# A change to a kernel

A Trainium2 kernel in raw Bass. Each change is traced through the code before it is run; then its result is given, and at the end why.

## The inputs

From the reference program:

~~~python
kernel_name = 'mk_macaron_d1_jaxref_r8_82bf64'
_drawn_inputs = setup_inputs
def setup_inputs(seed: int=0):
    np.random.seed(seed)
    _w = jnp.asarray
    def _L0_attn_setup():
        import jax, jax.numpy as jnp
        import numpy as np
        GAMMA = 0.96875
        H = 128
        B = 4
        L = 256
        key = jax.random.key(seed)
        k0, k1, k2, k3, k4 = jax.random.split(key, 5)
        x = jax.random.normal(k0, (B, L, H), dtype=jnp.float32)
        weight_q = jax.random.normal(k1, (H, H), dtype=jnp.float32) / H
        weight_k = jax.random.normal(k2, (H, H), dtype=jnp.float32) / H
        weight_v = jax.random.normal(k3, (H, H), dtype=jnp.float32) / H
        theta = jax.random.normal(k4, (H,), dtype=jnp.float32) / H
        return {'x': x, 'weight_q': weight_q, 'weight_k': weight_k, 'weight_v': weight_v, 'theta': theta}
    _L0_attn_in = _L0_attn_setup()
    def _L0_ffn_setup():
        import jax, jax.numpy as jnp
        import numpy as np
        B, S, D, H, E, F, K = (2, 128, 128, 16, 8, 512, 2)
        EPS = 1e-05
        def _layernorm(x, g, b):
            mu = jnp.mean(x, axis=-1, keepdims=True)
            var = jnp.mean(jnp.square(x - mu), axis=-1, keepdims=True)
            return (x - mu) * jax.lax.rsqrt(var + EPS) * g + b
        key = jax.random.key(seed)
        ks = jax.random.split(key, 12)
        w = lambda k, shape: jax.random.normal(k, shape, dtype=jnp.float32) * 0.02
        return {'x': jax.random.normal(ks[0], (B, S, D), dtype=jnp.float32), 'ln1_g': jnp.ones((D,), jnp.float32), 'ln1_b': jnp.zeros((D,), jnp.float32), 'ln2_g': jnp.ones((D,), jnp.float32), 'ln2_b': jnp.zeros((D,), jnp.float32), 'Wq': w(ks[1], (D, D)), 'Wk': w(ks[2], (D, D)), 'Wv': w(ks[3], (D, D)), 'Wo': w(ks[4], (D, D)), 'Wg': w(ks[5], (D, E)), 'W1': w(ks[6], (E, D, F)), 'b1': jnp.zeros((E, F), jnp.float32), 'W2': w(ks[7], (E, F, D)), 'b2': jnp.zeros((E, D), jnp.float32)}
    _L0_ffn_in = _L0_ffn_setup()
    _d = {'L0_attn_x': _L0_attn_in['x'], 'L0_attn_weight_q': _L0_attn_in['weight_q'], 'L0_attn_weight_k': _L0_attn_in['weight_k'], 'L0_attn_weight_v': _L0_attn_in['weight_v'], 'L0_attn_theta': _L0_attn_in['theta'], 'L0_ffn_ln1_g': _L0_ffn_in['ln1_g'], 'L0_ffn_ln1_b': _L0_ffn_in['ln1_b'], 'L0_ffn_ln2_g': _L0_ffn_in['ln2_g'], 'L0_ffn_ln2_b': _L0_ffn_in['ln2_b'], 'L0_ffn_Wq': _L0_ffn_in['Wq'], 'L0_ffn_Wk': _L0_ffn_in['Wk'], 'L0_ffn_Wv': _L0_ffn_in['Wv'], 'L0_ffn_Wo': _L0_ffn_in['Wo'], 'L0_ffn_Wg': _L0_ffn_in['Wg'], 'L0_ffn_W1': _L0_ffn_in['W1'], 'L0_ffn_b1': _L0_ffn_in['b1'], 'L0_ffn_W2': _L0_ffn_in['W2'], 'L0_ffn_b2': _L0_ffn_in['b2']}
    _x0 = _d['L0_attn_x']
    _d['L0_attn_x'] = jax.random.normal(jax.random.fold_in(jax.random.key(seed), 1), (4, 1024, 128), dtype=_x0.dtype)
    del _x0
    return _d
def setup_inputs(seed=0):
    import zlib
    import numpy as np
    out = dict(_drawn_inputs(seed))
    spreads = {'L0_ffn_ln1_g': (1.0, 0.6),
     'L0_ffn_ln1_b': (0.0, 0.8),
     'L0_ffn_ln2_g': (1.0, 0.6),
     'L0_ffn_ln2_b': (0.0, 0.737),
     'L0_ffn_b1': (0.0, 0.799),
     'L0_ffn_b2': (0.0, 0.444)}
    factors = {'L0_ffn_Wq': 8.0, 'L0_ffn_Wk': 8.0, 'L0_ffn_Wv': 8.0, 'L0_ffn_Wo': 8.0, 'L0_ffn_W1': 3.011}
    for name, (base, spread) in spreads.items():
        noise = np.random.default_rng([zlib.crc32(name.encode()), seed]).standard_normal(out[name].shape)
        drawn = base * np.exp(spread * noise) if base else spread * noise
        out[name] = jnp.asarray(drawn.astype(out[name].dtype))
    for name, factor in factors.items():
        out[name] = (out[name] * factor).astype(out[name].dtype)
    return out
~~~

## The kernel

This version passes the check below. Parts that the changes do not touch are left out, as marked.

~~~python
from contextlib import ExitStack
import concourse.bass as bass
from concourse import mybir
ALU = mybir.AluOpType
ACT = mybir.ActivationFunctionType
F32 = mybir.dt.float32
I32 = mybir.dt.int32
BF16 = mybir.dt.bfloat16
AX = mybir.AxisListType
P = 128
D = 128
BATCH, SEQ = 4, 1024
TOK = BATCH * SEQ
TILES = TOK // P
CHUNKS = TILES // 4
HEADS, DH = 16, 8
GH = 4
GROUPS = BATCH * HEADS // GH
PAIRS = GH // 2
KT = SEQ // P
ROWS = 64
EXPERTS, FF = 8, 512
FB = FF // P
BLOCKS = EXPERTS * FB
X_LOADS = 4
SLOTS = 256
# ... lines 27 to 34 stand in the diff
Q_PARTS = (0, 0, 1, 1, 0, 2)
K_PARTS = (0, 1, 0, 1, 2, 0)
MAX_ROW = 8 * len(Q_PARTS)
SCORE_ROWS = MAX_ROW + 3
C_IDENT, C_MASK, C_ROW, C_COL, C_RANK = 0, 128, 256, 384, 385
C_EARLIER = C_RANK + EXPERTS
C_BASE = C_EARLIER + P
C_STEPS = C_BASE + EXPERTS
# ... lines 43 to 49 stand in the diff
LOADS = 2 * 2 * len(Q_PARTS)
def chunk_of(g):
    if g >= 0 and g // 4 < BATCH - 1 and g % 4 < 2:
        return 2 * (g // 4 + 1) + g % 4
# ... lines 54 to 75 left out
    order = []
    for layer in range(2):
# ... lines 78 to 91 left out
    order = []
    for layer in range(2):
# ... lines 94 to 111 left out
class Chain:
    def __init__(self, eng, sem, apart=None):
        self.eng, self.sem, self.n, self.base, self.apart = eng, sem, 0, 0, apart
    def link(self, ins):
        self.mark(ins)
        self.need()
    def mark(self, ins):
        self.n += 1
        ins.then_inc(self.sem, 1)
    def need(self):
        self.eng.wait_ge(self.sem, self.base + self.n)
# ... lines 123 to 131 left out
def macaron(nc, x_in, small_in, w, out):
    with ExitStack() as ctx:
        def sb(name, shape, dt=F32):
            return ctx.enter_context(nc.sbuf_tensor(name, shape, dt))
        def sem(name):
            return ctx.enter_context(nc.semaphore(name))
        x = sb("x", [P, TILES * D])
        qkv = sb("qkv", [P, 3 * TILES * D])
        cx = qkv[:, 0:TILES * D]
        small = sb("small", [P, sum(w for _, w in SMALL)])
        at = dict(zip([name for name, _ in SMALL], [sum(w for _, w in SMALL[:i]) for i in range(len(SMALL))]))
        part = {name: small[:, at[name]:at[name] + w] for name, w in SMALL}
        wqkv_sb, wo_sb, wg_sb, rw_sb, tab = (part[n] for n in ("wqkv", "wo", "wg", "rw", "table"))
        cols = part["cols"]
        ident_b = sb("ident_b", [P, P], BF16)
        st = sb("st", [P, TILES * 6])
        mean = sb("mean", [P, TILES])
        var = sb("var", [P, TILES])
        rstd = sb("rstd", [P, TILES])
        rstd2 = sb("rstd2", [P, TILES])
        shift = sb("shift", [P, TILES])
        sd = sb("sd", [P, TILES])
        ta = sb("ta", [P, TILES])
# ... lines 155 to 161 stand in the diff
        var2 = sb("var2", [P, 4])
        inverse_root = sb("inverse_root", [P, 4])
        gate = sb("gate", [P, 10, KT, EXPERTS])
        gs = sb("gs", [P, 10, KT])
        pos = sb("pos", [P, KT, EXPERTS])
# ... lines 167 to 183 stand in the diff
                return phase.enter_context(nc.sbuf_tensor(name, shape, dt))
            pbuf = at_("pbuf", [P, 3, GH, 512])
            ks = [at_(f"ks{i}", [P, PAIRS, SEQ], BF16) for i in range(3)]
            qs = [at_(f"qs{i}", [P, PAIRS, SEQ], BF16) for i in range(3)]
            vst = [at_(f"vst{i}", [P, KT, GH, 32]) for i in range(2)]
            ct = at_("ct", [P, 512])
            ah = [at_(f"ah{i}", [P, 512])[:, :] for i in range(2)]
            nmax = at_("nmax", [P, 2, 2, 16])
            negm = at_("negm", [P, 2, 16])
            negr = at_("negr", [P, 2, 16])
            nm = at_("nm", [P, 2, P], BF16)
            nmt = at_("nmt", [P, 2, P], BF16)
# ... lines 196 to 201 stand in the diff
            rzt, rq, rk, rqd, rv, rkd = ([at_(f"{n}{i}", [P, 512]) for i in range(2)]
                                         for n in ("rzt", "rq", "rk", "rqd", "rv", "rkd"))
            ram = at_("ram", [P, 512])
        v_sb = qkv[:, 4096:6144].rearrange("p (b t n) -> p b t n", b=2, t=KT)
        part_sb = [qkv[:, 6144 + 1536 * i:7680 + 1536 * i].bitcast(BF16).rearrange("p (a n) -> p a n", a=3)
                   for i in range(2)]
# ... lines 208 to 216 stand in the diff
        ident = tab[:, C_IDENT:C_IDENT + P]
        x_loaded = [sem(f"x_loaded{i}") for i in range(X_LOADS)]
        small_loaded = sem("small_loaded")
        consts_done, theta_z, theta_e = sem("consts_done"), sem("theta_z"), sem("theta_e")
        stats_done, var_ready, sd_ready, norm_ready = (sem("stats_done"), sem("var_ready"),
                                                       sem("sd_ready"), sem("norm_ready"))
        dve_seq, pool_seq = sem("dve_seq"), sem("pool_seq")
        az_ready = sem("az_ready")
        stacks_clear, vst_ready = sem("stacks_clear"), sem("vst_ready")
        s_filled, s_taken = sem("s_filled"), sem("s_taken")
        max_filled, max_taken = sem("max_filled"), sem("max_taken")
        pv_done, ct_ready = sem("pv_done"), sem("ct_ready")
        split_done = [sem("k_split"), sem("q_split")]
        part_written = sem("part_written")
        stack_loaded = [sem(f"stack_loaded{i}") for i in range(3)]
        neg_ready, nm_ready, nm_written = sem("neg_ready"), sem("nm_ready"), sem("nm_written")
        nm_stacked = [sem(f"nm_stacked{i}") for i in range(2)]
        x2_ready, x_halved, ln_ready, zn2_ready = (sem("x2_ready"), sem("x_halved"), sem("ln_ready"),
                                                   sem("zn2_ready"))
# ... lines 236 to 249 stand in the diff
            sem("rkv_done"), sem("rq_ready"), sem("rk_ready"))
        rkd_ready, rv_ready, rqd_ready, ra_done, ram_ready, ro_done, rst_done, rx_done, state_ready = (
            sem("rkd_ready"), sem("rv_ready"), sem("rqd_ready"), sem("ra_done"), sem("ram_ready"),
            sem("ro_done"), sem("rst_done"), sem("rx_done"), sem("state_ready"))
        stored = sem("stored")
        block = ctx.enter_context(nc.Block())
# ... lines 256 to 262 left out
        def _(sp):
            width = TILES * D // X_LOADS
            for i in range(X_LOADS):
                cut = slice(i * width, (i + 1) * width)
                sp.dma_start(x[:, cut], x_in[:, cut]).then_inc(x_loaded[i], 16)
            sp.dma_start(small[:, :], small_in).then_inc(small_loaded, 16)
            def write_parts(layer, c):
                b, half = c // 2, c % 2
                for a in range(2):
                    sp.wait_ge(split_done[a], layer * CHUNKS + c + 1)
                    sp.dma_start(part_dram[layer, b, a].rearrange("i p n -> p i n")[:, :, half * 512:half * 512 + 512],
                                 part_sb[a][:, :, half * 512:half * 512 + 512]).then_inc(part_written, 16)
            def load_stacks(layer, g):
                G, b, gi = layer * GROUPS + g, g // 4, g % 4
                sp.wait_ge(part_written, 32 * (layer * CHUNKS + 2 * b + 2))
                if g == 0:
                    sp.wait_ge(stacks_clear, layer + 1)
                if g >= 3:
                    sp.wait_ge(s_filled, S_SLOT[layer, "s", g - 3, 15, 3] + 1)
                for a, stack, order in ((0, ks[G % 3], K_PARTS), (1, qs[G % 3], Q_PARTS)):
                    for hb in range(2):
                        for j, part in enumerate(order):
# ... lines 285 to 287 left out
                            sp.dma_start(stack[row:row + 8, :, :], src[hb]).then_inc(stack_loaded[G % 3], 16)
            def stack_max(layer, g, half):
                G = layer * GROUPS + g
                sp.wait_ge(s_taken, S_SLOT[layer, "nm", g, half] + 1)
                if G:
                    sp.wait_ge(nm_stacked[half], 32 * G)
                sp.dma_start(nm_dram[half], nmt[0:48, half, :]).then_inc(nm_written, 16)
                sp.wait_ge(nm_written, 16 * (2 * G + half + 1))
# ... lines 296 to 300 left out
            def attend(layer):
# ... lines 302 to 304 left out
                for g in range(-1, GROUPS):
# ... lines 306 to 308 left out
                        stack_max(layer, g, 1)
                    if chunk_of(g) is not None:
                        write_parts(layer, chunk_of(g))
# ... lines 312 to 318 stand in the diff
                for i in pieces:
                    sp.dma_start(rows_dram.rearrange("(p a) d -> p (a d)", p=P)[:, i * CLEAR:(i + 1) * CLEAR],
                                 wt[0][:, 0:CLEAR]).then_inc(rows_clear, 16)
            def mix(layer):
                first = layer * MOE_TILES
                sp.wait_ge(list_ready, layer + 1)
                def row_of(i):
# ... lines 326 to 353 stand in the diff
            for c in range(KT):
                sp.wait_ge(x_final, TILES + BATCH * (c + 1))
                sp.dma_start(out.rearrange("p (b n) -> p b n", b=BATCH)[:, :, c * D:(c + 1) * D],
                             x[:, :].rearrange("p (b n) -> p b n", b=BATCH)[:, :, c * D:(c + 1) * D]
                             ).then_inc(stored, 16)
            sp.wait_ge(stored, 16 * KT)
        @block.gpsimd
        def _(pool):
# ... lines 362 to 364 left out
            def constant_parts():
# ... lines 366 to 374 left out
                pool.nop(nofuse=True).then_inc(stacks_clear, 1)
# ... lines 376 to 403 left out
            def split_chunk(layer, c):
                for a, name in ((0, "k"), (1, "q")):
                    pool.wait_ge(s_taken, S_SLOT[layer, name, c] + 1)
                    pool.wait_ge(part_written, 32 * (layer * CHUNKS + c // 2 * 2))
                    parts(pool, chain, left, a, c % 2).then_inc(split_done[a], 1)
            def residual(layer, c):
# ... lines 410 to 416 left out
                pool.tensor_tensor(x2, x2, wo_out, ALU.add).then_inc(x2_ready, 1)
                pool.wait_ge(x2_ready, n + 1)
                chain.link(pool.tensor_scalar(wo_out, x2, 0.5, None, ALU.mult))
                xs = x[:, c * 512:(c + 1) * 512]
                pool.tensor_tensor(xs, xs, wo_out, ALU.add).then_inc(x_halved, 1)
            def norm2(layer, c):
                n, b = layer * CHUNKS + c, c // 2
                pool.wait_ge(ln_ready, n + 1)
                chain.link(pool.tensor_scalar(var2[:, :], mv2[:, :, 1], EPS, None, ALU.add))
                chain.link(pool.tensor_tensor(rs2[:, :], var2[:, :], inverse_root[:, :], ALU.pow))
# ... lines 427 to 436 stand in the diff
                    pool.wait_ge(s_filled, S_SLOT[layer, "pre", b - 1] + 1)
                chain.link(pool.tensor_copy(before[:, 0, :], carry[:, :]))
                for t in range(1, KT):
                    chain.link(pool.tensor_tensor(before[:, t, :], before[:, t - 1, :], gate[:, 8, t - 1, :],
                                                  ALU.add))
                pool.tensor_tensor(carry[:, :], before[:, KT - 1, :], gate[:, 8, KT - 1, :],
# ... lines 443 to 466 stand in the diff
                pool.memset(carry[:, :], 0.0)
                for g in range(-1, GROUPS):
                    b, gi = mixed_batch(g), g % 4
# ... lines 470 to 494 left out
            def retain():
                def one(c, u):
                    pool.wait_ge(rq_ready, c + 1)
                    pool.tensor_tensor(rqd[u].rearrange("p (b t) -> p b t", b=BATCH),
                                       rq[u].rearrange("p (b t) -> p b t", b=BATCH),
                                       tab[:, C_ROW:C_ROW + P].unsqueeze(1).broadcast_to([P, BATCH, P]),
                                       ALU.mult).then_inc(rqd_ready, 1)
# ... lines 502 to 506 left out
            pool.memset(ones[:, :], 1.0)
            pool.memset(wt[0][:, :], 0.0)
            chain.link(pool.memset(inverse_root[:, :], -0.5))
# ... lines 510 to 516 stand in the diff
        def _(act):
            def std(n):
                act.wait_ge(var_ready, n)
                act.activation(sd[:, :], ta[:, :], ACT.Sqrt).then_inc(sd_ready, 1)
            def normed(layer, c):
                for j in range(4):
                    t = c * 4 + j
                    last = act.activation(az[c][:, j * D:(j + 1) * D], x[:, t * D:(t + 1) * D], ACT.Identity,
                                          scale=rstd2[:, t:t + 1], bias=shift[:, t:t + 1])
                last.then_inc(az_ready, 1)
            def aside(layer, job):
# ... lines 528 to 531 left out
                if what == "turn":
                    act.activation(ah[job[1] % 2], bank, ACT.Identity, scale=cols[:, 0:1],
                                   bias=cols[:, 1:2]).then_inc(s_taken, 1)
                elif what in ("k", "q"):
                    a, c = "kq".index(what), job[1]
                    if layer or c:
                        act.wait_ge(split_done[a], layer * CHUNKS + c)
# ... lines 539 to 547 left out
                elif what == "wo":
                    if layer or job[1]:
                        act.wait_ge(x_halved, layer * CHUNKS + job[1])
                    act.activation(wo_out, bank, ACT.Copy).then_inc(s_taken, 1)
                elif what == "zt":
                    act.activation(mtf[job[1] % 2], bank, ACT.Identity, scale=cols[:, 2:3], bias=cols[:, 3:4]).then_inc(s_taken, 1)
                elif what == "lg":
                    b, half = job[1] // 2, job[1] % 2
                    if layer * BATCH + b:
                        act.wait_ge(lm_ready, layer * BATCH + b)
# ... lines 558 to 563 left out
                elif what == "cnt":
                    act.activation(counts[:, :], bank[:, 0:EXPERTS], ACT.Copy).then_inc(s_taken, 1)
# ... lines 566 to 586 left out
            def attend(layer):
# ... lines 588 to 609 left out
                for job in TAIL:
                    if job[0] == "pre":
                        expo(layer, BATCH - 1)
                    aside(layer, job)
            def expo(layer, b):
                act.wait_ge(lm_ready, layer * BATCH + b + 1)
                act.activation(gate[:, 2, :, :], gate[:, 1, :, :], ACT.Exp).then_inc(ex_ready, 1)
# ... lines 617 to 630 stand in the diff
                act.activation(cols[:, 6:7], cols[:, 5:6], ACT.Exp).then_inc(theta_e, 1)
                std(3)
                act.wait_ge(norm_ready, 2)
                act.wait_ge(theta_e, 2)
                def normed_x(c, u, first):
                    if not first:
                        act.wait_ge(rz_turned, c - 1)
                    for b in range(BATCH):
# ... lines 639 to 642 left out
                def operands(c, u, first):
# ... lines 644 to 650 left out
                    act.activation(rkd[u].rearrange("p (b d) -> p b d", b=BATCH),
                                   ps[:, 2:4, :].rearrange("p a (b n) -> p (a b) n", b=2)[:, :, D:2 * D],
                                   ACT.Copy, scale=tab[:, C_COL:C_COL + 1]).then_inc(rkd_ready, 1)
# ... lines 654 to 673 left out
        def _(dve):
            chain = Chain(dve, dve_seq)
            def tile_stats(t):
                dve.bn_stats(st[:, bass.ds(t * 6, 6)], x[:, bass.ds(t * D, D)]).then_inc(stats_done, 1)
            def stats(n):
                dve.wait_ge(stats_done, TILES * (n + 1))
# ... lines 680 to 688 left out
                dve.tensor_scalar(ta[:, :], var[:, :], EPS, None, ALU.add).then_inc(var_ready, 1)
            def project(layer):
# ... lines 691 to 696 left out
                if layer == 0:
                    dve.wait_ge(small_loaded, 16)
                    dve.tensor_copy(ident_b[:, :], ident).then_inc(consts_done, 1)
# ... lines 700 to 703 left out
                dve.tensor_scalar(ta[:, :], tb[:, :], EPS, None, ALU.add).then_inc(var_ready, 1)
# ... lines 705 to 707 left out
                dve.scalar_tensor_tensor(out=shift[:, :], in0=mean[:, :], scalar=-1.0, in1=rstd2[:, :],
                                         op0=ALU.mult, op1=ALU.mult).then_inc(norm_ready, 1)
# ... lines 710 to 713 left out
            def context(layer, g, half):
# ... lines 715 to 721 left out
                dve.tensor_tensor(dst[:, :, g % 4 * 32:g % 4 * 32 + 32].rearrange("p t (h n) -> p t h n", h=GH),
                                  src[:, :, :, 0:DH], rd.unsqueeze(3).broadcast_to([P, 4, GH, DH]),
                                  ALU.mult).then_inc(max_taken, 1)
# ... lines 725 to 785 left out
            def ln2_stats(layer, c):
                dve.wait_ge(x2_ready, layer * CHUNKS + c + 1)
# ... lines 788 to 790 left out
            def ln2_mean(layer, c):
                chain.need()
                if layer or c:
                    dve.wait_ge(zn2_ready, layer * CHUNKS + c)
# ... lines 795 to 797 left out
            def gate_step(layer, b, k):
# ... lines 799 to 849 left out
                elif k == 16:
                    chain.need()
                    dve.tensor_tensor(gate[:, 8], gate[:, 4], gate[:, 6], ALU.add).then_inc(chosen, 1)
                    return
                elif k == 17:
                    link = dve.tensor_tensor(gs[:, 6, :], gs[:, 2, :], gs[:, 4, :], ALU.add)
                elif k == 18:
                    chain.need()
# ... lines 858 to 864 stand in the diff
                    link = dve.tensor_tensor(gate[:, 9], pos[:, :, :], base, ALU.add)
                elif k in (22, 24):
                    chain.need()
                    link = dve.tensor_tensor(gate[:, 7], gate[:, 4 if k == 22 else 6], gate[:, 9], ALU.mult)
                elif k in (23, 25):
                    chain.need()
                    link = dve.tensor_reduce(place[:, :, (k - 23) // 2], gate[:, 7], AX.X, ALU.add)
                else:
                    chain.need()
                    dve.tensor_copy(idx[:, b * KT:(b + 1) * KT, :], place[:, :, :]).then_inc(placed, 1)
# ... lines 875 to 877 left out
            def list_tiles(layer):
# ... lines 879 to 885 left out
                first = tab[0:1, C_FIRST:C_FIRST + m]
# ... lines 887 to 907 left out
                dve.tensor_copy(listed[:, 1, :], row).then_inc(list_ready, 1)
            def mix(layer):
                first = layer * MOE_TILES
                def take_turned(i):
                    n = first + i
                    dve.wait_ge(mx_turned, n + 1)
                    if n >= 2:
                        dve.wait_ge(h_filled, 2 * n - 2)
                    dve.tensor_scalar(mx[n % 2][:, :], ps[:, 6 + n % 2, 0:SLOTS], cols[:, 2:3], cols[:, 3:4],
                                      ALU.mult, ALU.add).then_inc(mx_ready, 1)
# ... lines 918 to 951 stand in the diff
                        tile_stats(t)
            def retain():
                chain.link(dve.tensor_scalar(cols[:, 5:6], cols[:, 4:5], 0.0, None, ALU.mult))
# ... lines 955 to 958 left out
                dve.scalar_tensor_tensor(out=shift[:, :], in0=mean[:, :], scalar=-1.0, in1=rstd[:, :],
                                         op0=ALU.mult, op1=ALU.mult).then_inc(norm_ready, 1)
                dve.wait_ge(theta_e, 1)
                dve.tensor_tensor(cols[:, 7:8], cols[:, 6:7], cols[:, 6:7], ALU.mult).then_inc(theta_e, 1)
# ... lines 963 to 971 left out
                def result(c):
                    dve.wait_ge(ro_done, c + 1)
                    xs = x[:, :].rearrange(b4, b=BATCH)[:, :, bass.ds(c * D, D)]
                    dve.tensor_tensor(xs, ps[:, 5, :].rearrange(b4, b=BATCH), xs, ALU.add).then_inc(rx_done, 1)
# ... lines 976 to 980 left out
                def step(c, u, first=False, last=False):
# ... lines 982 to 986 left out
                    dve.tensor_tensor(ram.rearrange(b4, b=BATCH), ps[:, 4, :].rearrange(b4, b=BATCH),
                                      tab[:, C_MASK:C_MASK + P].unsqueeze(1).broadcast_to([P, BATCH, P]),
                                      ALU.mult).then_inc(ram_ready, 1)
# ... lines 990 to 1014 left out
        def _(pe):
            mm = pe.matmul
# ... lines 1017 to 1030 left out
            def aside(layer, job):
                what = job[0]
                if what == "turn":
                    c = job[1]
                    pe.wait_ge(az_ready, layer * CHUNKS + c + 1)
                    bank = s_slot(layer, *job)
                    turn4(bank, az[c % 2]).then_inc(s_filled, 1)
                elif what in ("k", "q"):
                    c, first = job[1], D * "qk".index(what)
# ... lines 1040 to 1055 left out
                elif what == "wo":
                    pe.wait_ge(s_taken, S_SLOT[layer, "cx", job[1]] + 1)
                    bank = s_slot(layer, *job)
                    for j in range(4):
                        last = mm(ps[:, bank, j * P:(j + 1) * P], cxt[job[1] % 2][:, j * P:(j + 1) * P], wo_sb[:, :],
                                  start=True, stop=True)
                    last.then_inc(s_filled, 1)
                elif what == "zt":
                    c = job[1]
# ... lines 1065 to 1071 stand in the diff
                    bank = s_slot(layer, *job)
                    for j in range(4):
                        last = mm(ps[:, bank, j * EXPERTS:(j + 1) * EXPERTS], mtf[job[1] % 2][:, j * P:(j + 1) * P], wg_sb[:, :],
                                  start=True, stop=True)
                    last.then_inc(s_filled, 1)
                elif what == "pre":
                    pe.wait_ge(before_ready, layer * BATCH + job[1] + 1)
# ... lines 1079 to 1084 left out
                elif what == "cnt":
                    bank = s_slot(layer, *job)
                    mm(ps[:, bank, 0:EXPERTS], ones[:, :], carry[:, :], start=True, stop=True).then_inc(s_filled, 1)
# ... lines 1088 to 1108 left out
            def top(layer, g, s, pair):
# ... lines 1110 to 1114 left out
                for hb in range(2):
                    rows = slice(hb * ROWS, hb * ROWS + MAX_ROW)
                    first = half * 512 + j * P
# ... lines 1118 to 1169 left out
                turn_context(layer, GROUPS - 1, 1)
                for job in TAIL:
                    aside(layer, job)
            def mix(layer):
# ... lines 1174 to 1224 stand in the diff
                    pe.wait_ge(rz_ready, c + 1)
                    if not first:
                        pe.wait_ge(rzt_ready, c)
                    turn4(7, zn[u]).then_inc(rz_turned, 1)
                def products(c, u):
                    pe.wait_ge(rzt_ready, c + 1)
                    mm(ps[:, 0, :], rw_sb[:, 0:D], rzt[u], start=True, stop=True).then_inc(rq_done, 1)
                    mm(ps[:, 1, :], rw_sb[:, D:2 * D], rzt[u], start=True, stop=True).then_inc(rk_done, 1)
# ... lines 1233 to 1279 left out
def constants():
# ... lines 1281 to 1285 left out
    t[:, C_MASK:C_MASK + P] = np.where(diff >= 0, GAMMA ** np.maximum(diff, 0), 0.0)
    t[:, C_ROW:C_ROW + P] = GAMMA ** (i + 1)[None, :]
    t[:, C_COL] = GAMMA ** (P - 1 - i)
    t[:, C_RANK:C_RANK + EXPERTS] = EXPERTS - np.arange(EXPERTS)
    t[:, C_EARLIER:C_EARLIER + P] = i[:, None] < i[None, :]
    t[:, C_BASE:C_BASE + EXPERTS] = REGION * np.arange(EXPERTS)
    t[:, C_STEPS:C_STEPS + REGION // SLOTS] = SLOTS * np.arange(REGION // SLOTS)
# ... lines 1293 to 1298 stand in the diff
             L0_ffn_W1, L0_ffn_b1, L0_ffn_W2, L0_ffn_b2):
    import numpy as np
    vectors = (L0_ffn_ln1_g, L0_ffn_ln1_b, L0_ffn_ln2_g, L0_ffn_ln2_b, L0_attn_theta)
    room = np.zeros((D, 3), np.float32)
    small = {"table": constants(), "cols": np.concatenate([np.stack(vectors, 1), room], 1),
             "wqkv": np.concatenate([L0_ffn_Wq, L0_ffn_Wk, L0_ffn_Wv], 1), "wo": L0_ffn_Wo, "wg": L0_ffn_Wg,
             "rw": np.concatenate([L0_attn_weight_q, L0_attn_weight_k, L0_attn_weight_v, L0_attn_weight_k], 1)}
    return {"x": L0_attn_x.reshape(TILES, P, D).transpose(1, 0, 2).reshape(P, TILES * D),
# ... lines 1307 to 1313 stand in the diff
    from concourse.bass_utils import run_bass_kernel_spmd
    nc = bacc.Bacc("TRN2", target_bir_lowering=False, num_devices=1)
    arrays = laid_out(**{name: np.asarray(a) for name, a in inputs.items()})
    arrays = {name: np.ascontiguousarray(a) for name, a in arrays.items()}
    args = [nc.dram_tensor(f"in_{name}", a.shape, mybir.dt.from_np(a.dtype), kind="ExternalInput").ap()
            for name, a in arrays.items()]
    out = nc.dram_tensor("result", (P, TILES * D), F32, kind="ExternalOutput").ap()
# ... lines 1321 to 1323 left out
~~~

## The check

Each version is built for the chip and then run in the instruction-level simulator with its race detector on. The run must end, and the outputs must be finite and agree with the reference within bounds. A version can fail by a data race, a semaphore race, a deadlock, NaN or inf, wrong values, a read of memory that it has not written, or a refusal by the build. The simulator fills memory that was never written with NaN and refuses most reads of bytes that still belong to an earlier tile.

## Change 1, to the kernel above

~~~diff
--- before.py
+++ after.py
@@ -27,8 +27,13 @@
 MOE_TILES = (2 * TOK + EXPERTS * (SLOTS - 1)) // SLOTS
 REGION = TOK
 ROOM = EXPERTS * REGION + MOE_TILES * SLOTS
-CLEAR = ROOM * D // P // 64
-W_B1, W_B2, W_ROW = 2 * FF, 2 * FF + FB, 2 * FF + FB + 1
+WIDE = D + 2
+AT_PLACE, AT_WEIGHT = D, D + 1
+CLEARS = 52
+CLEAR = ROOM * WIDE // P // CLEARS
+W_B1, W_B2, W_ROW = 2 * FF, 2 * FF + FB, 2 * FF + FB + D
+NWT = 5
+NY = 4
 EPS = 1e-5
 SCALE = float(DH) ** -0.5
 GAMMA = 0.96875
@@ -43,7 +48,8 @@
 C_UPTO = C_STEPS + REGION // SLOTS
 C_TILE = C_UPTO + EXPERTS * EXPERTS
 C_FIRST = C_TILE + MOE_TILES
-C_END = C_FIRST + MOE_TILES
+C_DEST = C_FIRST + MOE_TILES
+C_END = C_DEST + 2 * KT
 SMALL = (("table", C_END), ("cols", 8), ("wqkv", 3 * D), ("wo", D), ("wg", EXPERTS), ("rw", 4 * D))
 RING = (0, 1, 7)
 PV_BANK = 6
@@ -155,7 +161,7 @@
         tb = sb("tb", [P, TILES])
         wo_out, x2 = (sb(n, [P, 512])[:, :] for n in ("wo_out", "x2"))
         cxt, mtf = ([sb(f"{n}{i}", [P, 512])[:, :] for i in range(2)] for n in ("cxt", "mtf"))
-        zn2 = sb("zn2", [P, 2, KT, D])
+        zn2 = sb("zn2", [P, 2, 2, KT, WIDE])
         st2 = sb("st2", [P, 4, 6])
         mv2 = sb("mv2", [P, 4, 2])
         rs2 = sb("rs2", [P, 4])
@@ -167,17 +173,13 @@
         before = sb("before", [P, KT, EXPERTS])
         carry = sb("carry", [P, EXPERTS])
         counts = sb("counts", [P, EXPERTS])
-        wts = sb("wts", [P, TILES, 2])
         place = sb("place", [P, KT, 2])
         idx = sb("idx", [P, TILES, 2], I32)
         listed = sb("listed", [1, 2, MOE_TILES], I32)
         ones = sb("ones", [P, P])
-        wt = [sb(f"wt{i}", [P, W_ROW]) for i in range(4)]
-        xt = [sb(f"xt{i}", [P, 2, D]) for i in range(3)]
-        mx = [sb(f"mx{i}", [P, SLOTS]) for i in range(2)]
-        mh = [sb(f"mh{i}", [P, FB, SLOTS]) for i in range(2)]
-        my = [sb(f"my{i}", [P, SLOTS]) for i in range(2)]
-        ysb = [sb(f"ysb{i}", [P, 2, D]) for i in range(2)]
+        wt = [sb(f"wt{i}", [P, W_ROW]) for i in range(NWT)]
+        xt = [sb(f"xt{i}", [P, 2, WIDE]) for i in range(NWT)]
+        goes = [sb(f"goes{i}", [P, 2], I32) for i in range(NY)]
         state = sb("state", [P, BATCH * D])
         with ExitStack() as phase:
             def at_(name, shape, dt=F32):
@@ -196,6 +198,13 @@
             rden = at_("rden", [P, 2, 16])
         with ExitStack() as phase:
             def at_(name, shape, dt=F32):
+                return phase.enter_context(nc.sbuf_tensor(name, shape, dt))
+            mx = [at_(f"mx{i}", [P, SLOTS]) for i in range(2)]
+            mh = [at_(f"mh{i}", [P, FB, SLOTS]) for i in range(2)]
+            my = [at_(f"my{i}", [P, 2, D]) for i in range(2)]
+            ysb = [at_(f"ysb{i}", [P, 2, D]) for i in range(NY)]
+        with ExitStack() as phase:
+            def at_(name, shape, dt=F32):
                 return phase.enter_context(nc.sbuf_tensor(name, shape, dt))[:, :]
             zn = [at_(f"zn{i}", [P, 512]) for i in range(2)]
             ht = [at_(f"ht{i}", [P, 512]) for i in range(2)]
@@ -208,9 +217,10 @@
         raw = [qkv[:, 9216 + 512 * i:9728 + 512 * i] for i in range(2)]
         left = qkv[:, 10240:10752]
         az = [qkv[:, 10752 + 512 * i:11264 + 512 * i] for i in range(2)]
-        taken = qkv[:, 4096:6144].rearrange("p (o k d) -> p o k d", o=8, k=2)
+        y_sb = qkv[:, 0:2 * TILES * D].rearrange("p (k c n) -> p k c n", k=2, c=KT)
         plan = qkv[0:1, 6144:6144 + 8 * MOE_TILES * EXPERTS].rearrange("o (a n) -> o a n", a=8)
-        rows_dram = nc.dram_tensor("rows_scratch", [ROOM, D], F32, kind="Internal").ap()
+        rows_dram = nc.dram_tensor("rows_scratch", [ROOM, WIDE], F32, kind="Internal").ap()
+        y_dram = nc.dram_tensor("y_scratch", [1 + 2 * 2 * TOK, D], F32, kind="Internal").ap()
         part_dram = nc.dram_tensor("part_scratch", [2, BATCH, 2, 3, P, SEQ], BF16, kind="Internal").ap()
         nm_dram = nc.dram_tensor("nm_scratch", [2, 48, P], BF16, kind="Internal").ap()
         ps = ctx.enter_context(nc.psum_tensor("ps", [P, 8, 512], F32))
@@ -236,14 +246,14 @@
         lm_ready, ex_ready, chosen, before_ready, placed = (sem("lm_ready"), sem("ex_ready"), sem("chosen"),
                                                             sem("before_ready"), sem("placed"))
         scattered = [sem(f"scattered{i}") for i in range(2)]
-        list_ready, rows_clear = sem("list_ready"), sem("rows_clear")
-        wt_loaded = [sem(f"wt_loaded{i}") for i in range(4)]
-        xt_loaded = [sem(f"xt_loaded{i}") for i in range(3)]
-        mx_turned, mx_ready, h_filled, gelu_done, y_filled, my_ready, y_turned, y_ready = (
+        list_ready, rows_clear, row_ready = sem("list_ready"), sem("rows_clear"), sem("row_ready")
+        wt_loaded = [sem(f"wt_loaded{i}") for i in range(NWT)]
+        xt_loaded = [sem(f"xt_loaded{i}") for i in range(NWT)]
+        mx_turned, mx_ready, h_filled, gelu_done, y_filled, my_ready, y_ready = (
             sem("mx_turned"), sem("mx_ready"), sem("h_filled"), sem("gelu_done"), sem("y_filled"),
-            sem("my_ready"), sem("y_turned"), sem("y_ready"))
-        y_stored = [sem(f"y_stored{i}") for i in range(2)]
-        fetched = [sem(f"fetched{i}") for i in range(8)]
+            sem("my_ready"), sem("y_ready"))
+        y_sent = [sem(f"y_sent{i}") for i in range(NY)]
+        y_loaded = [sem(f"y_loaded{i}") for i in range(KT // 2)]
         x_final = sem("x_final")
         rz_ready, rz_turned, rzt_ready, rq_done, rk_done, rkv_done, rq_ready, rk_ready = (
             sem("rz_ready"), sem("rz_turned"), sem("rzt_ready"), sem("rq_done"), sem("rk_done"),
@@ -312,7 +322,7 @@
                     if g + 1 < GROUPS:
                         stack_max(layer, g + 1, 0)
                     if layer == 0 and g < 7:
-                        clear_rows(range(8 * g + 8, 8 * g + 16))
+                        clear_rows(range(CLEARS * (g + 1) // 8, CLEARS * (g + 2) // 8))
             def clear_rows(pieces):
                 if pieces[0] == 0:
                     sp.wait_ge(stacks_clear, 1)
@@ -326,28 +336,29 @@
                     return sp.value_load(listed[0:1, 1, i:i + 1], min_val=0, max_val=ROOM - SLOTS)
                 def load(i):
                     n = first + i
-                    if n >= 4:
-                        sp.wait_ge(my_ready, n - 3)
+                    if n >= NWT:
+                        sp.wait_ge(y_ready, n - NWT + 1)
                     e = sp.value_load(listed[0:1, 0, i:i + 1], min_val=0, max_val=EXPERTS - 1)
-                    sp.dma_start(wt[n % 4][:, :], w[bass.ds(e, 1), :, :].rearrange("o p n -> (o p) n")
-                                 ).then_inc(wt_loaded[n % 4], 16)
+                    sp.dma_start(wt[n % NWT][:, :], w[bass.ds(e, 1), :, :].rearrange("o p n -> (o p) n")
+                                 ).then_inc(wt_loaded[n % NWT], 16)
                     if i == 0:
                         for half in range(2):
                             sp.wait_ge(scattered[half], 16 * 2 * KT * (layer * BATCH // 2 + BATCH // 2))
-                    if n >= 3:
-                        sp.wait_ge(mx_turned, n - 2)
-                    sp.dma_start(xt[n % 3][:, :, :], rows_dram[bass.ds(row_of(i), SLOTS), :].rearrange(
-                        "(h p) d -> p h d", p=P)).then_inc(xt_loaded[n % 3], 16)
-                def store(i):
-                    n = first + i
-                    sp.wait_ge(y_ready, n + 1)
-                    sp.dma_start(rows_dram[bass.ds(row_of(i), SLOTS), :].rearrange("(h p) d -> p h d", p=P),
-                                 ysb[n % 2][:, :, :]).then_inc(y_stored[n % 2], 16)
-                for i in range(MOE_TILES + 3):
-                    if i < MOE_TILES:
-                        load(i)
-                    if i >= 3:
-                        store(i - 3)
+                    sp.dma_start(xt[n % NWT][:, :, :], rows_dram[bass.ds(row_of(i), SLOTS), :].rearrange(
+                        "(p h) d -> p h d", h=2)).then_inc(xt_loaded[n % NWT], 16)
+                def load_sums(o):
+                    for k in range(2):
+                        at = 1 + (2 * layer + k) * TOK
+                        sp.dma_start(y_sb[:, k, 2 * o:2 * o + 2, :].rearrange("p c n -> p (c n)"),
+                                     y_dram[at:at + TOK, :].rearrange("(p r) d -> p (r d)", p=P)[
+                                         :, o * 1024:(o + 1) * 1024]).then_inc(y_loaded[o], 16)
+                for i in range(MOE_TILES):
+                    load(i)
+                sp.wait_ge(x_halved, CHUNKS * (layer + 1))
+                for i in range(NY):
+                    sp.wait_ge(y_sent[i], 32 * (((layer + 1) * MOE_TILES + NY - 1 - i) // NY))
+                for o in range(KT // 2):
+                    load_sums(o)
             for layer in range(2):
                 attend(layer)
                 mix(layer)
@@ -427,10 +438,15 @@
                 if layer * BATCH + b >= 2:
                     pool.wait_ge(scattered[b % 2], 16 * 2 * KT * ((layer * BATCH + b) // 2))
                 for j in range(4):
-                    last = pool.tensor_scalar(zn2[:, b % 2, c % 2 * 4 + j, :], x2[:, j * D:(j + 1) * D],
+                    last = pool.tensor_scalar(zn2[:, b % 2, 0, c % 2 * 4 + j, 0:D], x2[:, j * D:(j + 1) * D],
                                               mv2[:, j, 0:1], rs2[:, j:j + 1], ALU.subtract, ALU.mult)
                 last.then_inc(zn2_ready, 1)
                 pool.wait_ge(zn2_ready, n + 1)
+                some = slice(c % 2 * 4, c % 2 * 4 + 4)
+                pool.tensor_copy(zn2[:, b % 2, 1, some, 0:D], zn2[:, b % 2, 0, some, 0:D])
+                pool.tensor_scalar(zn2[:, b % 2, :, some, AT_PLACE],
+                                   tab[:, C_DEST:C_DEST + 2 * KT].rearrange("p (k t) -> p k t", k=2)[:, :, some],
+                                   float(2 * layer * TOK + b), None, ALU.add).then_inc(row_ready, 1)
             def add_before(layer, b):
                 pool.wait_ge(chosen, layer * BATCH + b + 1)
                 if b:
@@ -443,24 +459,22 @@
                                    ALU.add).then_inc(before_ready, 1)
             def scatter(layer, b, tiles):
                 pool.wait_ge(placed, layer * BATCH + b + 1)
+                pool.wait_ge(row_ready, 2 * (layer * BATCH + b + 1))
                 if layer == 0:
-                    pool.wait_ge(rows_clear, 16 * 64)
+                    pool.wait_ge(rows_clear, 16 * CLEARS)
                 for t in tiles:
                     for k in range(2):
                         pool.indirect_dma_start(
                             rows_dram, bass.IndirectOffsetOnAxis(ap=idx[:, b * KT + t, k:k + 1], axis=0),
-                            zn2[:, b % 2, t, :], None).then_inc(scattered[b % 2], 16)
-            def fetch(layer):
-                for half in range(2):
-                    pool.wait_ge(y_stored[half], 16 * ((layer + 1) * MOE_TILES + 1 - half) // 32 * 16)
-                for o in range(TILES):
-                    n, t = layer * TILES + o, o % BATCH * KT + o // BATCH
-                    if n >= 8:
-                        pool.wait_ge(x_final, n - 7)
-                    for k in range(2):
+                            zn2[:, b % 2, k, t, :], None).then_inc(scattered[b % 2], 16)
+            def send(layer):
+                for i in range(MOE_TILES):
+                    n = layer * MOE_TILES + i
+                    pool.wait_ge(y_ready, n + 1)
+                    for h in range(2):
                         pool.indirect_dma_start(
-                            taken[:, n % 8, k, :], None, rows_dram,
-                            bass.IndirectOffsetOnAxis(ap=idx[:, t, k:k + 1], axis=0)).then_inc(fetched[n % 8], 16)
+                            y_dram, bass.IndirectOffsetOnAxis(ap=goes[n % NY][:, h:h + 1], axis=0),
+                            ysb[n % NY][:, h, :], None).then_inc(y_sent[n % NY], 16)
             def attend(layer):
                 constant_parts()
                 pool.wait_ge(norm_ready, 2 * layer + 1)
@@ -510,7 +524,7 @@
             pool.wait_ge(small_loaded, 16)
             for layer in range(2):
                 attend(layer)
-                fetch(layer)
+                send(layer)
                 if layer == 0:
                     retain()
         @block.scalar
@@ -617,14 +631,14 @@
             def mix(layer):
                 for i in range(MOE_TILES):
                     n = layer * MOE_TILES + i
-                    act.wait_ge(wt_loaded[n % 4], 16 * (n // 4 + 1))
+                    act.wait_ge(wt_loaded[n % NWT], 16 * (n // NWT + 1))
                     if n >= 2:
                         act.wait_ge(y_filled, n - 1)
                     for f in range(FB):
                         if f % 2 == 0:
                             act.wait_ge(h_filled, 2 * n + f // 2 + 1)
                         act.activation(mh[n % 2][:, f, :], ps[:, 2 * (n % 2) + f // 2, f % 2 * SLOTS:f % 2 * SLOTS + SLOTS],
-                                       ACT.Gelu_apprx_tanh, bias=wt[n % 4][:, W_B1 + f:W_B1 + f + 1]
+                                       ACT.Gelu_apprx_tanh, bias=wt[n % NWT][:, W_B1 + f:W_B1 + f + 1]
                                        ).then_inc(gelu_done, 1)
             def retain():
                 act.wait_ge(theta_z, 1)
@@ -858,7 +872,7 @@
                     link = dve.reciprocal(gs[:, 6, :], gs[:, 6, :])
                 elif k in (19, 20):
                     chain.need()
-                    link = dve.scalar_tensor_tensor(out=wts[:, b * KT:(b + 1) * KT, k - 19], in0=gs[:, 2 * k - 36, :],
+                    link = dve.scalar_tensor_tensor(out=zn2[:, b % 2, k - 19, :, AT_WEIGHT], in0=gs[:, 2 * k - 36, :],
                                                     scalar=0.5, in1=gs[:, 6, :], op0=ALU.mult, op1=ALU.mult)
                 elif k == 21:
                     dve.wait_ge(s_taken, S_SLOT[layer, "pre", b] + 1)
@@ -918,34 +932,35 @@
                 def take_down(i):
                     n = first + i
                     dve.wait_ge(y_filled, n + 1)
-                    if n >= 2:
-                        dve.wait_ge(y_turned, n - 1)
-                    dve.tensor_scalar(my[n % 2][:, :], ps[:, 4 + n % 2, 0:SLOTS], wt[n % 4][:, W_B2:W_B2 + 1], None,
-                                      ALU.add).then_inc(my_ready, 1)
-                def take_out(i):
-                    n = first + i
-                    dve.wait_ge(y_turned, n + 1)
-                    if n >= 2:
-                        dve.wait_ge(y_stored[n % 2], 16 * (n // 2))
-                    dve.tensor_copy(ysb[n % 2][:, :, :], ps[:, 4 + n % 2, SLOTS:2 * SLOTS].rearrange(
-                        "p (h d) -> p h d", h=2)).then_inc(y_ready, 1)
+                    chain.link(dve.tensor_tensor(
+                        my[n % 2][:, :, :], ps[:, 4 + n % 2, 0:SLOTS].rearrange("p (h d) -> p h d", h=2),
+                        wt[n % NWT][:, W_B2:W_B2 + D].unsqueeze(1).broadcast_to([P, 2, D]), ALU.add))
+                    dve.nop(nofuse=True).then_inc(my_ready, 1)
+                    if n >= NY:
+                        dve.wait_ge(y_sent[n % NY], 32 * (n // NY))
+                    dve.tensor_copy(goes[n % NY][:, :], xt[n % NWT][:, :, AT_PLACE])
+                    for h in range(2):
+                        last = dve.tensor_scalar(ysb[n % NY][:, h, :], my[n % 2][:, h, :],
+                                                 xt[n % NWT][:, h, AT_WEIGHT:AT_WEIGHT + 1], None, ALU.mult)
+                    last.then_inc(y_ready, 1)
                 take_turned(0)
-                for i in range(MOE_TILES + 2):
+                for i in range(MOE_TILES + 1):
                     if i + 1 < MOE_TILES:
                         take_turned(i + 1)
-                    if 1 <= i <= MOE_TILES:
+                    if i >= 1:
                         take_down(i - 1)
-                    if i >= 2:
-                        take_out(i - 2)
                 dve.wait_ge(x_halved, CHUNKS * (layer + 1))
-                for o in range(TILES):
-                    n, t = layer * TILES + o, o % BATCH * KT + o // BATCH
-                    dve.wait_ge(fetched[n % 8], 32 * (n // 8 + 1))
-                    xs = x[:, t * D:(t + 1) * D]
-                    chain.link(dve.scalar_tensor_tensor(out=xs, in0=taken[:, n % 8, 0, :], scalar=wts[:, t, 0:1],
-                                                        in1=xs, op0=ALU.mult, op1=ALU.add))
-                    dve.scalar_tensor_tensor(out=xs, in0=taken[:, n % 8, 1, :], scalar=wts[:, t, 1:2], in1=xs,
-                                             op0=ALU.mult, op1=ALU.add).then_inc(x_final, 1)
+                for c in range(KT):
+                    if c % 2 == 0:
+                        dve.wait_ge(y_loaded[c // 2], 32 * (layer + 1))
+                    xs = x[:, :].rearrange("p (b c d) -> p b c d", b=BATCH, c=KT)[:, :, c, :]
+                    for k in range(2):
+                        ins = dve.tensor_tensor(xs, xs, y_sb[:, k, c, :].rearrange("p (b d) -> p b d", b=BATCH),
+                                                ALU.add)
+                        if k == 0:
+                            chain.link(ins)
+                        else:
+                            ins.then_inc(x_final, BATCH)
                 if layer == 0:
                     dve.wait_ge(x_final, TILES)
                     for t in range(TILES):
@@ -1065,7 +1080,7 @@
                     pe.wait_ge(zn2_ready, layer * CHUNKS + c + 1)
                     bank = s_slot(layer, *job)
                     for j in range(4):
-                        last = pe.transpose(ps[:, bank, j * P:(j + 1) * P], zn2[:, c // 2 % 2, c % 2 * 4 + j, :], ident)
+                        last = pe.transpose(ps[:, bank, j * P:(j + 1) * P], zn2[:, c // 2 % 2, 0, c % 2 * 4 + j, 0:D], ident)
                     last.then_inc(s_filled, 1)
                 elif what == "lg":
                     pe.wait_ge(s_taken, S_SLOT[layer, "zt", job[1]] + 1)
@@ -1174,51 +1189,44 @@
                 first = layer * MOE_TILES
                 def turn_in(i):
                     n = first + i
-                    pe.wait_ge(xt_loaded[n % 3], 16 * (n // 3 + 1))
+                    pe.wait_ge(xt_loaded[n % NWT], 16 * (n // NWT + 1))
                     if n >= 2:
                         pe.wait_ge(mx_ready, n - 1)
                     for h in range(2):
-                        last = pe.transpose(ps[:, 6 + n % 2, h * P:(h + 1) * P], xt[n % 3][:, h, :], ident)
+                        last = pe.transpose(ps[:, 6 + n % 2, h * P:(h + 1) * P], xt[n % NWT][:, h, 0:D], ident)
                     last.then_inc(mx_turned, 1)
                 def up(i):
                     n = first + i
                     pe.wait_ge(mx_ready, n + 1)
-                    pe.wait_ge(wt_loaded[n % 4], 16 * (n // 4 + 1))
+                    pe.wait_ge(wt_loaded[n % NWT], 16 * (n // NWT + 1))
                     if n >= 2:
                         pe.wait_ge(gelu_done, FB * (n - 1))
                     for f in range(FB):
                         last = mm(ps[:, 2 * (n % 2) + f // 2, f % 2 * SLOTS:f % 2 * SLOTS + SLOTS],
-                                  wt[n % 4][:, f * P:(f + 1) * P], mx[n % 2][:, :], start=True, stop=True)
+                                  wt[n % NWT][:, f * P:(f + 1) * P], mx[n % 2][:, :], start=True, stop=True)
                         if f % 2:
                             last.then_inc(h_filled, 1)
                 def down(i):
                     n = first + i
                     pe.wait_ge(gelu_done, FB * (n + 1))
                     if n >= 2:
-                        pe.wait_ge(y_ready, n - 1)
-                    for f in range(FB):
-                        last = mm(ps[:, 4 + n % 2, 0:SLOTS], wt[n % 4][:, FF + f * P:FF + (f + 1) * P],
-                                  mh[n % 2][:, f, :], start=(f == 0), stop=(f == FB - 1))
+                        pe.wait_ge(my_ready, n - 1)
+                    for h in range(2):
+                        for f in range(FB):
+                            last = mm(ps[:, 4 + n % 2, h * D:(h + 1) * D], mh[n % 2][:, f, h * P:(h + 1) * P],
+                                      wt[n % NWT][:, FF + f * P:FF + (f + 1) * P], start=(f == 0),
+                                      stop=(f == FB - 1))
                     last.then_inc(y_filled, 1)
-                def turn_out(i):
-                    n = first + i
-                    pe.wait_ge(my_ready, n + 1)
-                    for h in range(2):
-                        last = pe.transpose(ps[:, 4 + n % 2, SLOTS + h * P:SLOTS + (h + 1) * P],
-                                            my[n % 2][:, h * P:(h + 1) * P], ident)
-                    last.then_inc(y_turned, 1)
                 pe.wait_ge(s_taken, S_LAST[layer])
                 pe.wait_ge(max_taken, M_LAST[layer])
                 turn_in(0)
-                for i in range(MOE_TILES + 2):
+                for i in range(MOE_TILES + 1):
                     if i + 1 < MOE_TILES:
                         turn_in(i + 1)
                     if i < MOE_TILES:
                         up(i)
-                    if 1 <= i <= MOE_TILES:
+                    if i >= 1:
                         down(i - 1)
-                    if i >= 2:
-                        turn_out(i - 2)
             def retain():
                 pe.wait_ge(x_final, TILES)
                 def turn_z(c, u, first=False):
@@ -1293,6 +1301,8 @@
     t[:, C_UPTO:C_UPTO + EXPERTS * EXPERTS] = np.tril(np.ones((EXPERTS, EXPERTS))).reshape(-1)
     t[:, C_TILE:C_TILE + MOE_TILES] = np.arange(MOE_TILES)
     t[:, C_FIRST:C_FIRST + MOE_TILES] = SLOTS * np.arange(MOE_TILES)
+    t[:, C_DEST:C_DEST + 2 * KT] = (1 + TILES * i[:, None, None] + TOK * np.arange(2)[None, :, None]
+                                    + BATCH * np.arange(KT)[None, None, :]).reshape(P, 2 * KT)
     return t
 def laid_out(L0_attn_x, L0_attn_weight_q, L0_attn_weight_k, L0_attn_weight_v, L0_attn_theta, L0_ffn_ln1_g,
              L0_ffn_ln1_b, L0_ffn_ln2_g, L0_ffn_ln2_b, L0_ffn_Wq, L0_ffn_Wk, L0_ffn_Wv, L0_ffn_Wo, L0_ffn_Wg,
@@ -1307,7 +1317,7 @@
             "small": np.concatenate([small[name] for name, _ in SMALL], 1),
             "w": np.concatenate([L0_ffn_W1, L0_ffn_W2.reshape(EXPERTS, FB, P, D).transpose(0, 2, 1, 3)
                                  .reshape(EXPERTS, P, FF), L0_ffn_b1.reshape(EXPERTS, FB, P).transpose(0, 2, 1),
-                                 L0_ffn_b2[:, :, None]], 2)}
+                                 np.broadcast_to(L0_ffn_b2[:, None, :], (EXPERTS, P, D))], 2)}
 def kernel(**inputs):
     import numpy as np
     import concourse.bacc as bacc
~~~

### Trace

1. The hunks in order.
- Constants: rows widen to WIDE=130, with columns AT_PLACE and AT_WEIGHT. CLEARS=52, W_ROW=1156, NWT=5, NY=4.
- Table: C_DEST is added, 16 columns.
- Buffers: zn2 gains a k axis and wts goes. wt and xt become five deep, and goes is added. mx, mh, my and ysb move to a phase that overlays the attention buffers. y_sb is a view of qkv[0:8192], and y_dram is new.
- Semaphores: row_ready, y_sent and y_loaded arrive. y_turned, y_stored and fetched go.
- SP: clearing pieces, loads, load_sums. Pool: norm2 copy and place, scatter, send. ACT: moduli only.
- DVE: weights go into zn2; take_down and the final sums are rewritten. PE: down is transposed and turn_out is removed.
- Host: C_DEST values and broadcast b2.

2. Does clearing cover the scratch exactly? MOE_TILES=10232//256=39 and ROOM=32768+9984=42752. 42752*130/128=43420, and 43420/52=835 with nothing left. The ranges run 0..6 at g=-1, 6..13 at g=0, and end at 52 for g=6. wt[0] has 1156 columns, so 835 fit, and `pool.wait_ge(rows_clear, 16 * CLEARS)` matches 52 pieces.

3. Space. Persistent in bytes: x 16384, qkv 49152, small 1743*4=6972, zn2 16640, wt 23120, xt 5200, the rest about 21200; together about 138.7 KB. The attention phase is 65152 (pbuf 24576, ks and qs 24576, vst 8192, others 7808). The total, about 203800, is some 9 KB below about 212,800. The new phase is 2048+8192+2048+4096=16384, smaller than attention's.

4. Overlay: the new phase occupies the first 16384 bytes, inside pbuf (24576). Can DVE write mx while PE still reads pbuf? DVE's write follows mx_turned, which PE raises after all its attention matmuls, in order. mh follows h_filled and ysb follows y_filled, both later on PE. Going out, ysb is read by the sends; SP waits on all y_sent before load_sums. DVE waits y_loaded before x_final, and both retain and the next attention need the new x. Ordered.

5. y_sb over qkv[0:8192] meets cx, v_sb, most of part_sb and plan. plan is finished before list_ready, which SP waits for. The part_sb reads are covered by part_written waits in load_stacks. cx and v_sb feed work before PE's `pe.wait_ge(s_taken, S_LAST[layer])`, and SP waits x_halved and y_sent besides. raw, left and az start at 9216, untouched.

6. norm2. Pool waits `scattered[b % 2]`, writes zn2[...,0,...,0:D], waits zn2_ready, then copies to k=1 and writes the places. Operands [P,2,4] agree. row_ready rises once per chunk, so 2*(layer*BATCH+b+1) is exact. The copy precedes the marked instruction on each Q7 core, so its completion is covered.

7. DVE writes AT_WEIGHT at k=19,20. Might the scatter of batch b-2 still read that slot? The logits come from zt, which waits zn2_ready, which Pool raised after its scattered wait. The scatter of b waits placed, raised after chain.need(). Both sides are ordered.

8. Destination: 1 + 32p + TOK*k + 4t + 2*layer*TOK + b. The largest is 1+4064+4096+28+8192+3=16384, and y_dram has 16385 rows. load_sums takes rows 32p+r, columns o*1024, so r=8o..8o+7, which are t=2o,2o+1 with b inside. y_sb[:,k,c,(b d)] fits, and x viewed (b c d) fits tile b*KT+c.

9. Padding. Cleared rows have place 0 and weight 0, hence row 0 of y_dram, which load_sums never reads (at starts at 1). In layer 1, leftover layer-0 rows carry layer-0 places, which go to the first 2*TOK rows, already consumed. Live data is not damaged.
Row 0 is nonetheless written many times, within one DMA and by several DMAs in flight. The Trainium skill says that for a repeated index one writer lands; here the content is irrelevant. Whether the detector marks overlapping scatters of one queue cannot be read from the code; it stays a risk.

10. Tile arithmetic. xt row 2p+h goes to mx column h*128+p. down multiplies mh[:, f, h*P:...] by W2 block f, giving [slot, d] in columns h*D of bank 4+n%2. The h=1 start clears bits in the bank, but group h=0 is finished and its data stays. b2 at 1028..1155 is broadcast on the host over partitions. my takes one PSUM and one SBUF input, which is legal. ysb[:,h] and goes[:,h] refer to the same row 2p+h. The float place up to 16384 converts exactly.

11. take_down semaphores. my is linked and waited on before the nop raises my_ready, so the nop is a sound signal here. PE down(n) needs my_ready n-1: tile n-2 has left the bank. n=0,1 need none beyond M_LAST. Slots of goes and ysb: n=4 waits y_sent[0]>=32, n=38 waits y_sent[2]>=288, n=39 waits y_sent[3]>=288, each equal to prior uses times 32. SP's end at layer 0: (39+3-i)//4 = 10,10,10,9, correct.
xt is read by DVE after y_filled, behind PE's xt_loaded wait. The load waits y_ready n-4, that is tile n-5 finished, by which time PE and ACT have read it too.

12. Deadlock? For i=5: SP load needs y_ready 1; DVE take_down(0) needs y_filled 1 from PE down(0) at PE trip 1, after turn_in(2) and up(1). turn_in(2) needs mx_ready 1; up(1) needs mx_ready 2, given in DVE trip 0. DVE trip 1's take_turned(2) needs h_filled 2, from up(0). The last trip i=39 runs only down(38) and take_down(38). Pool reaches send after its own attention work and waits only on y_ready. No cycle.

13. Final sums. The first add of each c is linked before the second rereads xs. x_final rises by 4 per c to 32 per layer, which fits TILES and `TILES + BATCH * (c + 1)`. The Trainium skill gives compute increments as 1; an increment of 4 on a DVE instruction is therefore a build question, though nothing printed refuses it. y_loaded is waited at 32*(layer+1), two DMAs per o.

14. Weighing: no certain fault. The riskiest new access is ysb and goes being read by in-flight scatters, closed by `dve.wait_ge(y_sent[n % NY], 32 * (n // NY))`. Residual doubts are the repeated writes to row 0 and the increment of 4. The forecast is a pass.

Verdict before the run: it passes the check (chance of passing: 76 in 100).

### Result

The version failed with a data race.

~~~text
RaceCondition: Single-core race (core 0)
WRITE(y_scratch) without proper synchronization with prior op WRITE(y_scratch) that updates y_sent1 to 48, but this WRITE only waited on y_sent1 >= 32. Both are SDMA packets (numbered per (queue, engine) ring, over the whole run, in the order their producers registered them): prior is packets on SWDGE queue 0 (qPoolDynamic) engines 9,10,11,12,13,14,15 (#74 on engine 0); current is packets on SWDGE queue 0 (qPoolDynamic) engines 9,10,11,12,13,14,15 (#75 on engine 0): the two DMAs spray these bytes over their engines differently (or the simulator does not know which engine moves which byte of on [cut]
Prior Instruction I-4695 :  PL DMACopy out=[dt.float32@y_scratch_set:[[128, 16385], [1, 128]]] in=[dt.float32@ysb1_set:[[256, 128], [1, 128]], dt.int32@goes1_set:[[2, 128], [1, 1]], R[Pool_last_index_4693]] queue=qPoolDynamic mode=Copy oob_is_err=True cce_op=AluOpType.bypass single_packet=False ant_dge_precooked=False  update:S[y_sent1]+=16
Current Instruction I-4698 :  PL DMACopy out=[dt.float32@y_scratch_set:[[128, 16385], [1, 128]]] in=[dt.float32@ysb1_set+128:[[256, 128], [1, 128]], dt.int32@goes1_set+1:[[2, 128], [1, 1]], R[Pool_last_index_4696]] queue=qPoolDynamic mode=Copy oob_is_err=True cce_op=AluOpType.bypass single_packet=False ant_dge_precooked=False  update:S[y_sent1]+=16
~~~

## Trying a fix

Step 9 named this risk: padding rows share row 0 of `y_scratch`. I-4695 is h=0 of a tile on slot 1, reaching 48; I-4698 is h=1, ordered only after 32. The message is cut. Every padding slot in flight needs its own spare row.

~~~diff
--- before.py
+++ after.py
@@ -50,5 +50,6 @@
 C_FIRST = C_TILE + MOE_TILES
 C_DEST = C_FIRST + MOE_TILES
-C_END = C_DEST + 2 * KT
+C_SPARE = C_DEST + 2 * KT
+C_END = C_SPARE + 2
 SMALL = (("table", C_END), ("cols", 8), ("wqkv", 3 * D), ("wo", D), ("wg", EXPERTS), ("rw", 4 * D))
 RING = (0, 1, 7)
@@ -221,5 +222,5 @@
         plan = qkv[0:1, 6144:6144 + 8 * MOE_TILES * EXPERTS].rearrange("o (a n) -> o a n", a=8)
         rows_dram = nc.dram_tensor("rows_scratch", [ROOM, WIDE], F32, kind="Internal").ap()
-        y_dram = nc.dram_tensor("y_scratch", [1 + 2 * 2 * TOK, D], F32, kind="Internal").ap()
+        y_dram = nc.dram_tensor("y_scratch", [NY * SLOTS + 2 * 2 * TOK, D], F32, kind="Internal").ap()
         part_dram = nc.dram_tensor("part_scratch", [2, BATCH, 2, 3, P, SEQ], BF16, kind="Internal").ap()
         nm_dram = nc.dram_tensor("nm_scratch", [2, 48, P], BF16, kind="Internal").ap()
@@ -349,5 +350,5 @@
                 def load_sums(o):
                     for k in range(2):
-                        at = 1 + (2 * layer + k) * TOK
+                        at = NY * SLOTS + (2 * layer + k) * TOK
                         sp.dma_start(y_sb[:, k, 2 * o:2 * o + 2, :].rearrange("p c n -> p (c n)"),
                                      y_dram[at:at + TOK, :].rearrange("(p r) d -> p (r d)", p=P)[
@@ -939,5 +940,7 @@
                     if n >= NY:
                         dve.wait_ge(y_sent[n % NY], 32 * (n // NY))
-                    dve.tensor_copy(goes[n % NY][:, :], xt[n % NWT][:, :, AT_PLACE])
+                    dve.scalar_tensor_tensor(out=goes[n % NY][:, :], in0=tab[:, C_SPARE:C_SPARE + 2],
+                                             scalar=float(SLOTS * (n % NY)), in1=xt[n % NWT][:, :, AT_PLACE],
+                                             op0=ALU.add, op1=ALU.max)
                     for h in range(2):
                         last = dve.tensor_scalar(ysb[n % NY][:, h, :], my[n % 2][:, h, :],
@@ -1302,6 +1305,7 @@
     t[:, C_TILE:C_TILE + MOE_TILES] = np.arange(MOE_TILES)
     t[:, C_FIRST:C_FIRST + MOE_TILES] = SLOTS * np.arange(MOE_TILES)
-    t[:, C_DEST:C_DEST + 2 * KT] = (1 + TILES * i[:, None, None] + TOK * np.arange(2)[None, :, None]
+    t[:, C_DEST:C_DEST + 2 * KT] = (NY * SLOTS + TILES * i[:, None, None] + TOK * np.arange(2)[None, :, None]
                                     + BATCH * np.arange(KT)[None, None, :]).reshape(P, 2 * KT)
+    t[:, C_SPARE:C_SPARE + 2] = 2 * i[:, None] + np.arange(2)[None, :]
     return t
 def laid_out(L0_attn_x, L0_attn_weight_q, L0_attn_weight_k, L0_attn_weight_v, L0_attn_theta, L0_ffn_ln1_g,
~~~

Padding now goes to rows 0..1023, one per partition, half and slot of NY; live places start at 1024, so the maximum leaves them alone. A spare row returns only after `y_sent` for tile n-4. The largest place, 17407, fits 17408 rows, and the table grows by 8 bytes. Layer-0 leftovers keep distinct places. Remaining risks are the int32 output of the combined instruction, left-out listing lines and a later hidden fault; a pass is likely. Chance of passing: 80 in 100.

The patched version passed the check.

The run confirms that distinct destinations remove the race, and that the build takes the combined `ALU.add`, `ALU.max` instruction with its int32 output; the patched version was not run on a chip. It cures the fault and adds no wait, at a cost of 1023 more rows in `y_dram` and two table columns. "Every padding slot in flight needs its own spare row" is too strong for slots of different scatters, which a completion wait between the scatters would also order. It would not order the padding slots of one scatter, since no wait can come between two writes of one DMA.

## Why change 1 failed

The deciding rule is the Trainium skill's, on its page "DMA: Bandwidth & Descriptors": being on the same queue or engine does not order a DMA's write after an earlier DMA's write; a wait for the earlier DMA's full completion count does. Before the change `store` wrote each tile of a layer to its own rows of `rows_dram`, so no two tiles of one layer shared a destination. A chip's output would not be harmed, since `load_sums` never reads row 0.

The trace in hindsight. Step 9 reached the place but set the overlap aside because "here the content is irrelevant", and left the detector as "a risk"; step 14 then found "no certain fault". The check fails on an unordered pair of writes to the same bytes, whether or not the bytes are read. `send` has one `y_ready` wait before both scatters and none between, and `MOE_TILES` admits up to 255 padding slots per expert, so the overlap on row 0 was visible before the run.

Step 14 also picked the wrong access: the source buffers `ysb` and `goes` were protected by the `y_sent` wait, while the destination was not. Step 13's doubt about `then_inc(x_final, BATCH)` was unfounded for the build: the patched version keeps it and passes. The recounted numbers of steps 2, 3, 8 and 11 hold for the failing version.

To carry over. When a change turns a plain store into an indirect scatter, work out which destination index the padding rows carry; a shared dump row written by successive scatters with no completion wait between them is a race for this check, even if nobody reads it.
